# A change to a kernel

A Trainium2 kernel in raw Bass. Each change is traced through the code before it is run; then its result is given, and at the end why.

## The inputs

From the reference program:

~~~python
kernel_name = 'mk_decoder_postln_d1_seqx_r8_e7f242'
~~~

The reference program's inputs, by name, type and shape:

~~~text
x: float32 [32, 128, 128]
ctx_1024: float32 [32, 77, 128]
L0_attn_Wq: float32 [128, 128]
L0_attn_bq: float32 [128]
L0_attn_Wk: float32 [128, 128]
L0_attn_bk: float32 [128]
L0_attn_Wv: float32 [128, 128]
L0_attn_bv: float32 [128]
L0_attn_Wo: float32 [128, 128]
L0_attn_bo: float32 [128]
L0_xattn_W_Q: float32 [16, 128, 64]
L0_xattn_W_K: float32 [16, 128, 64]
L0_xattn_W_V: float32 [16, 128, 64]
L0_xattn_W_O: float32 [1024, 128]
L0_ffn_Wr: float32 [128, 8]
L0_ffn_W1: float32 [8, 128, 512]
L0_ffn_b1: float32 [8, 512]
L0_ffn_W2: float32 [8, 512, 128]
L0_ffn_b2: float32 [8, 128]
~~~

## The kernel

This version passes the check below. Parts that the changes do not touch are left out, as marked.

~~~python
from contextlib import ExitStack
import concourse.bass as bass
from concourse import mybir
ALU = mybir.AluOpType
ACT = mybir.ActivationFunctionType
AX = mybir.AxisListType
F32 = mybir.dt.float32
F32R = mybir.dt.float32r
BF16 = mybir.dt.bfloat16
I32 = mybir.dt.int32
P = 128
B = 32
PAIRS = B // 2
KEYS = 77
HEADS = 16
DK = 64
HK = HEADS * KEYS
CH = -(-HK // P)
HKP = CH * P
E = 8
F = 512
FC = F // P
EPS = 1e-5
SELF_SCALE = 1.0 / 8.0
CROSS_SCALE = 1.0 / 8.0
ROW = P + E
RING_BANKS = 4
VOT_UNITS = [(("VOT", h), "ahead") for h in range(HEADS)]
A_UNITS = [(("A", h), "prep") for h in range(HEADS)]
P2T_UNITS = [[(("P2T", e, g), "cross") for g in range(3)] for e in range(2)]
UNITS = [
# ... lines 32 to 42 left out
SLOT = [{name: k for k, (name, _) in enumerate(units)} for units in UNITS]
LEAD = {"ahead": 2, "prep": 1, "cross": 0, "post": -1}
BY_DVE = (8, 9, 10, 11)
GROUPS = [(0, 4), (4, 8), (8, CH)]
TOKENS = B * P
TOPK = max(4, -(-2 * TOKENS // E))
SB = TOPK // P
NONE = float(TOKENS)
WARM = {"start": 12, "end": 7, "context": 5, ("fold", 0, 0): 3, ("turn", 0, 1): 10, ("turn", 1, 1): 3}
ROUNDS = 15
FOUR = 0x40800000
NBIT = 21
def answer_shift(r):
    return 2 * (ROUNDS - 1 - r) - NBIT
LEFTS = sum(answer_shift(r) > 0 for r in range(ROUNDS))
def shifted_four(r):
    k = answer_shift(r)
    v = FOUR << k & 0xFFFFFFFF if k >= 0 else FOUR >> -k
    return v - (1 << 32) if v >> 31 else v
def clip(n, most):
    return max(0, min(n, most)) if isinstance(n, int) else n
def bank_of(at, name):
    return SLOT[at[1]][name] % RING_BANKS
def step_before(at):
    p, parity, nth = at
    return p - 1, 1 - parity, nth - parity
def active(step, stage):
    return stage is not None and 0 <= step + LEAD[stage] < PAIRS
def fills_before(at, name):
    p, parity, nth = at
    bank = bank_of(at, name)
    steady = not isinstance(p, int)
    first = 2 - parity if steady else p
    total = sum(active(q, stage) for q in range(-2, first) for k, (_, stage) in enumerate(UNITS[q % 2])
                if k % RING_BANKS == bank)
    total += sum(active(first, stage) for k, (_, stage) in enumerate(UNITS[parity][:SLOT[parity][name]])
                 if k % RING_BANKS == bank)
    if steady:
        each = sum(stage is not None and k % RING_BANKS == bank for units in UNITS for k, (_, stage) in enumerate(units))
        total = each * (nth - 1) + total
    return total
def by_act(c):
    return 2 if c == B // 4 - 1 else 4 - (c % 2 == 0)
def wait(eng, sem, count):
    if isinstance(count, int) and count <= 0:
        return
    eng.wait_ge(sem, count)
def wait_apart(eng, sem, count, passed):
    wait(eng, sem, count)
    if not isinstance(count, int):
        eng.sem_inc(passed, 1)
def attention_steps(eng, step):
    def at(p, parity, nth):
        steady = not isinstance(p, int)
        step(p, parity, nth, steady or p + 2 < PAIRS, steady or -1 <= p < PAIRS - 1, steady or 0 <= p < PAIRS,
             steady or p > 0)
    at(-2, 0, -1)
    at(-1, 1, 0)
    at(0, 0, 0)
    with eng.Fori(0, (PAIRS - 4) // 2) as i:
        at(2 * i + 1, 1, i + 1)
        at(2 * i + 2, 0, i + 1)
    for p in range(PAIRS - 3, PAIRS + 1):
        at(p, p % 2, (p + 1) // 2)
def decoder_layer(nc, x, ctx_1024, Wq, bq, Wk, bk, Wv, bv, Wo, bo, W_Q, W_K, W_V, W_O, Wr, W1, b1, W2, b2, out):
    ctx = ExitStack()
    with ctx:
        def sb(name, shape, dt=F32):
            return ctx.enter_context(nc.sbuf_tensor(name, shape, dt))
        def sem(name):
            return ctx.enter_context(nc.semaphore(name))
        PS = ctx.enter_context(nc.psum_tensor("PS", [P, 8, 512], F32))
# ... lines 115 to 124 left out
        xg = shared1[:, :].rearrange("p (b s n) -> p b s n", b=3, s=SB)
# ... lines 126 to 129 left out
        with ExitStack() as attention:
            def part(name, shape, dt=F32):
                return attention.enter_context(nc.sbuf_tensor(name, shape, dt))
# ... lines 133 to 135 left out
        MT = [t[:, 0:HEADS, :] for t in halves]
        NN = [t[:, HEADS:2 * HEADS, :] for t in halves]
        fin = sb("fin", [P, B, P])
        w1 = sb("w1", [P, E, F])
# ... lines 140 to 143 left out
        b2b = sb("b2b", [P, E, P])
# ... lines 145 to 165 left out
        A = shared3[:, :].rearrange("p (b n) -> p b n", b=4)
        hid = shared3[:, 0:FC * TOPK].rearrange("p (c t) -> p c t", c=FC)
        VOT = sb("VOT", [P, 4, HKP])
        VO = [t.rearrange("p (e c d) -> p e c d", e=2, c=CH)
              for t in (VOeven[:, :], shared1[:, 0:2 * HKP])]
        pc = sb("pc", [P, 2, HK])
        onehot = pc[:, :, :].rearrange("p e n -> p (e n)")[:, 0:B * P // 2].bitcast(BF16).rearrange(
            "p (b s) -> p b s", b=B)
        pn = sb("pn", [P, 2, HKP])
        ye = pn[:, :, :].rearrange("p e n -> p (e n)")[:, 0:2 * TOPK].rearrange("p (b s d) -> p b s d", b=2, s=SB)
        pT = sb("pT", [P, 2, HKP])
        xeT = pT[:, 0, 0:TOPK]
# ... lines 178 to 206 left out
        before = sb("before", [P, P], BF16)
# ... lines 208 to 217 left out
        iota = sb("iota", [P, P], I32)
        iotab = sb("iotab", [P, B], I32)
        iotap = sb("iotap", [P, 1], I32)
        pcol = sb("pcol", [P, 1])
        hot8 = sb("hot8", [P, B, SB], BF16)
        tokens = sb("tokens", [P, B, SB, 2], BF16)
        idx = sb("idx", [P, E, SB], I32)
        votflat = VOT[:, :, :].rearrange("p b n -> p (b n)")
        yb = votflat[:, 0:SB * P].rearrange("p (s d) -> p s d", s=SB)
        landed = votflat[:, SB * P:SB * P + TOKENS].rearrange("p (b d) -> p b d", b=B)
        zeros = sb("zeros", [P, 4 * P])
        stf = sb("stf", [P, B, 6])
        mvf = sb("mvf", [P, B, 2])
        vef = sb("vef", [P, B])
        rsf = sb("rsf", [P, B])
        nmf = sb("nmf", [P, B])
        self_in = sem("self_in")
# ... lines 235 to 240 left out
        consts = sem("consts")
# ... lines 242 to 298 left out
        hid_done = sem("hid_done")
        ye_full = sem("ye_full")
        ye_added = sem("ye_added")
        ye_done = sem("ye_done")
        cleared = sem("cleared")
        scattered = [sem(f"scattered{k}") for k in range(2)]
        fin_x = sem("fin_x")
        landed_in = [sem(f"landed_in{c}") for c in range(B // 4)]
        landed_added = sem("landed_added")
        fin_var = sem("fin_var")
        fin_rstd = sem("fin_rstd")
        fin_shifted = sem("fin_shifted")
        fin_done = sem("fin_done")
        fin_pool = sem("fin_pool")
        fin_dve = sem("fin_dve")
        out_done = sem("out_done")
        table = nc.dram_tensor("table", [TOKENS, ROW], F32, kind="Internal").ap()
        spread = [nc.dram_tensor(f"spread{e}", [TOKENS, P], F32, kind="Internal").ap() for e in range(E)]
        x_pairs = x.rearrange("(q e) t d -> q t e d", e=2)
        c_pairs = ctx_1024.rearrange("(q e) s d -> q s e d", e=2)
        def ring_wait_free(eng, at, name):
            wait(eng, free[bank_of(at, name)], fills_before(at, name))
        def ring_wait_full(eng, at, name):
            wait(eng, full[bank_of(at, name)], fills_before(at, name) + 1)
        def ring_wait_copied(eng, at, name):
            wait(eng, free[bank_of(at, name)], fills_before(at, name) + 1)
        HID_BANKS = (5, 6, 0)
        CONSTS = 20 + 2 * (P // E) - 1 + 3
        SETUP = ([("self", 0, 0), ("fold", 0, 0)] + [("turn", w, g) for w in range(2) for g in range(2)]
                 + [("M", 0, g) for g in range(4)] + [("turn", 2, g) for g in range(2)] + [("N", 2, g) for g in range(4)])
        def setup_wait_copied(eng, k):
            if k in DVE_UNITS:
                eng.wait_ge(setup_dve, DVE_UNITS.index(k) + 1)
            else:
                eng.wait_ge(setup_act, ACT_UNITS.index(k) + 1)
        def setup_copy(k, copy):
            kind, w, g = SETUP[k]
# ... lines 336 to 346 left out
        PRODUCTS = [k for k, (kind, _, _) in enumerate(SETUP) if kind in "MN"]
        ACT_UNITS = [k for k in range(len(SETUP)) if k in PRODUCTS or k % 2]
        DVE_UNITS = [k for k in range(len(SETUP)) if k in PRODUCTS or not k % 2]
        block = ctx.enter_context(nc.Block())
        @block.sync
        def _(sp):
            for k, w in enumerate((Wq, Wk, Wv, Wo)):
                sp.dma_start(wself[:, k, :], w).then_inc(self_in, 16)
            for k, w in enumerate((W_Q, W_K)):
                sp.dma_start(wheads[:, k, :].rearrange("m (h k) -> m h k", h=HEADS),
# ... lines 357 to 359 left out
            for k in range(2):
                sp.dma_start(cin[k][:, :, :], c_pairs[k]).then_inc(c_in[k], 16)
            sp.dma_start(won[:, :, :], W_O.rearrange("(c p) o -> p c o", p=P)).then_inc(wo_in, 16)
            sp.dma_start(xin[0][:, :, :], x_pairs[0]).then_inc(x_in[0], 16)
            def load(at, q):
                if not (isinstance(q, int) and q < 2):
                    wait_apart(sp, full[bank_of(step_before(at), "xT")], fills_before(step_before(at), "xT") + 1, passed_sp)
                    wait_apart(sp, xbo_done, at[0] + 2, passed_sp)
                parity = at[1]
                sp.dma_start(xin[1 - parity][:, :, :], x_pairs[q]).then_inc(x_in[1 - parity], 16)
            def load_context(at, q):
                at = step_before(at)
                wait_apart(sp, full[bank_of(at, "cT")], fills_before(at, "cT") + 1, passed_sp)
                for k in range(2):
                    sp.dma_start(cin[k][:, :, :], c_pairs[q + k]).then_inc(c_in[k], 16)
            def store(q, parity):
                wait_apart(sp, x2_done, 2 * q + 2, passed_sp)
                tab = table.rearrange("(q e t) d -> q t e d", e=2, t=P)
                sp.dma_start(tab[q, :, :, 0:P], x2[parity][:, :, :]).then_inc(stored[parity], 16)
            def step(p, parity, nth, ahead, prep, cross, post):
                if not isinstance(p, int) or p + 3 < PAIRS:
                    load((p, parity, nth), p + 3)
                if parity == 1 and (not isinstance(p, int) or p + 3 < PAIRS):
                    load_context((p, parity, nth), p + 3)
                if post:
                    store(p - 1, 1 - parity)
            attention_steps(sp, step)
            sp.dma_start(w1[:, :, :], W1.rearrange("e d f -> d e f")).then_inc(w1_in, 16)
            sp.dma_start(w2[:, :, :, :].rearrange("p e c d -> p (e c) d"),
                         W2.rearrange("e (c p) d -> p (e c) d", p=P)).then_inc(w2_in, 16)
            for k in range(2):
                sp.wait_ge(stored[k], 16 * PAIRS // 2)
            sp.wait_ge(gates_done, 1)
            by_token = table.rearrange("(b t) d -> t b d", t=P)
            sp.dma_start(by_token[:, :, P:ROW], gates[:, :, :]).then_inc(gates_stored, 16)
            sp.dma_start(fin[:, :, :], by_token[:, :, 0:P]).then_inc(fin_x, 16)
            for e in range(E):
                sp.wait_ge(scattered[e % 2], 16 * SB * (e // 2 + 1))
                rows = spread[e].rearrange("(b t) d -> t b d", t=P)
                for c in range(B // 4):
                    if e:
                        sp.wait_ge(landed_added, B // 4 * (e - 1) + c + 1)
                    sp.dma_start(landed[:, 4 * c:4 * c + 4, :], rows[:, 4 * c:4 * c + 4, :]).then_inc(landed_in[c], 16)
            for c in range(B // 4):
                sp.wait_ge(fin_done, sum(by_act(k) for k in range(c + 1)))
                sp.wait_ge(fin_pool, c // 2 + 1)
                if c == B // 4 - 1:
                    sp.wait_ge(fin_dve, 1)
                sp.dma_start(out.rearrange("b t d -> t b d")[:, 4 * c:4 * c + 4, :],
                             fin[:, 4 * c:4 * c + 4, :]).then_inc(out_done, 16)
            sp.wait_ge(gates_stored, 16)
            sp.wait_ge(out_done, 16 * (B // 4))
        def blocks_through(e, n):
            return 2 * e + 1 + (n if e == E - 1 else n // 4)
        def y_bank(e, h, s):
            if e == E - 1:
                return PS[:, (1, 2, 3, 4)[s], h * P:(h + 1) * P]
            return PS[:, 1 + h, s * P:(s + 1) * P]
        @block.gpsimd
        def _(pool):
# ... lines 420 to 426 left out
            pool.memset(pn[:, :, HK:HKP], 0.0).then_inc(consts, 1)
            pool.iota(iota[:, :], [[1, P]], base=0, channel_multiplier=0).then_inc(consts, 1)
            pool.iota(iotab[:, :], [[P, B]], base=0, channel_multiplier=0).then_inc(consts, 1)
            pool.iota(iotap[:, :], [[1, 1]], base=0, channel_multiplier=1).then_inc(consts, 1)
            pool.memset(three[:, 3:4], 0).then_inc(consts, 1)
            pool.iota(three[:, 0:3], [[1, 3]], base=1, channel_multiplier=0).then_inc(consts, 1)
            pool.iota(shifts[:, 0:LEFTS], [[-2, LEFTS]], base=answer_shift(0), channel_multiplier=0).then_inc(consts, 1)
            pool.iota(shifts[:, LEFTS:ROUNDS], [[2, ROUNDS - LEFTS]], base=-answer_shift(LEFTS),
                      channel_multiplier=0).then_inc(consts, 1)
# ... lines 436 to 438 left out
            pool.memset(keep[:, :, :], 1.0).then_inc(consts, 1)
            pool.memset(zeros[:, :], 0.0).then_inc(consts, 1)
            pool.memset(onesb[:, :], 1.0).then_inc(consts, 1)
            pool.wait_ge(consts, 19)
# ... lines 443 to 475 left out
            attention_steps(pool, step)
            def gather(e, first=0, end=SB):
                pool.wait_ge(idx_done, e + 1)
                if e == 0:
                    pool.wait_ge(gates_stored, 16)
                    for k in range(2):
                        pool.wait_ge(stored[k], 16 * PAIRS // 2)
                if e >= 3:
                    pool.wait_ge(ye_done, 2 * (e - 2))
                for h in range(first, end):
                    pool.indirect_dma_start(xg[:, e % 3, h, :], None, table,
                                            bass.IndirectOffsetOnAxis(ap=idx[:, e, h:h + 1], axis=0)
                                            ).then_inc(gathered[e % 3][h], 16)
            def scatter(e):
                if e == 0:
                    pool.wait_ge(cleared, 16 * E)
                for h in range(SB):
                    pool.wait_ge(ye_done, blocks_through(e, h))
                    pool.indirect_dma_start(spread[e], bass.IndirectOffsetOnAxis(ap=idx[:, e, h:h + 1], axis=0),
                                            ye[:, e % 2, h, :], None).then_inc(scattered[e % 2], 16)
            gather(0)
            gather(1)
# ... lines 498 to 504 left out
                    gather(E - 1, SB - 2, SB)
            def fin_last_batch(c):
                pool.wait_ge(fin_rstd, c + 1)
                b = 4 * c + 3
                pool.tensor_scalar(fin[:, b, :], fin[:, b, :], mvf[:, b, 0:1], rsf[:, b:b + 1],
                                   ALU.subtract, ALU.mult).then_inc(fin_pool, 1)
            for c in range(B // 4):
                pool.wait_ge(fin_var, c + 1)
                pool.tensor_tensor(rsf[:, 4 * c:4 * c + 4], vef[:, 4 * c:4 * c + 4],
                                   mhalf[:, 0:1].to_broadcast([P, 4]), ALU.pow).then_inc(fin_rstd, 1)
                if c % 2 == 0:
                    fin_last_batch(c)
        @block.scalar
        def _(act):
# ... lines 519 to 524 left out
            def set_up(dst, src, scale):
                if isinstance(dst, tuple):
                    dst = dst[0]
                act.activation(dst, src, ACT.Copy, scale=scale).then_inc(setup_act, 1)
# ... lines 529 to 531 left out
            def copy(at, name, dst, src):
                ring_wait_full(act, at, name)
                act.activation(dst, src, ACT.Copy).then_inc(free[bank_of(at, name)], 1)
            def step(p, parity, nth, ahead, prep, cross, post):
                at = (p, parity, nth)
                def bank(name):
                    return ring[bank_of(at, name)]
                def heads_copy(first, last):
                    for h in range(first, last):
                        if h in BY_DVE:
                            continue
                        name = ("A" if parity else "VOT", h)
                        copy(at, name, (A if parity else VOT)[:, :, h * KEYS:(h + 1) * KEYS],
                             bank(name)[:, 0:4 * KEYS].rearrange("p (b k) -> p b k", b=4))
                def cross_exp(e):
                    wait(act, s2_free, 2 * p + e + 1)
                    act.activation(pc[:, e, :], pc[:, e, :], ACT.Exp).then_inc(cexp_done, 1)
                def cross_pT(e):
                    for g, (a, b) in enumerate(GROUPS):
                        name = ("P2T", e, g)
                        copy(at, name, pT[:, e, a * P:b * P], bank(name)[:, 0:(b - a) * P])
                def logits_copy():
                    copy(at, "LG", logits[:, bass.ds(2 * (p - 1), 2), :].rearrange("p e n -> p (e n)"),
                         bank("LG")[:, 0:2 * E])
                def vo_copy(pair, e):
                    for g, (a, b) in enumerate(GROUPS):
                        name = ("VO", pair, e, g)
                        copy(at, name, VO[pair][:, e, a:b, :].rearrange("p c d -> p (c d)"), bank(name)[:, 0:(b - a) * P])
                def self_exp():
                    wait(act, snb_done, p + 2)
                    for e in range(2):
                        act.activation(pself[:, e, :], small[:, e * P:(e + 1) * P], ACT.Exp, bias=snb[:, e:e + 1],
                                       scale=SELF_SCALE, accum_out=ssum[:, e:e + 1]).then_inc(sexp_done, 1)
                def self_pT():
                    wait(act, self_full, 4 * (p + 1) + 2)
                    act.activation(pselfT[:, :, :].rearrange("p e t -> p (e t)"), small[:, 0:2 * P],
                                   ACT.Copy).then_inc(self_free, 1)
# ... lines 569 to 623 left out
                    vo_copy(1, 0)
                if prep:
                    wait(act, self_full, 4 * (p + 1) + 4)
                    act.activation(x1T[:, :, :].rearrange("p e t -> p (e t)"), small[:, 0:2 * P],
                                   ACT.Copy).then_inc(self_free, 1)
            act.wait_ge(small_in, 16 * 4)
            act.wait_ge(consts, 19)
            for e in range(E):
                act.dma_start(spread[e].rearrange("(p a r) d -> p a (r d)", p=P, r=4),
                              zeros[:, :].unsqueeze(1).to_broadcast([P, B // 4, 4 * P])).then_inc(cleared, 16)
            attention_steps(act, step)
            act.wait_ge(g_sub, 1)
            act.activation(gates[:, :, :], gates[:, :, :], ACT.Exp).then_inc(g_exp, 1)
            act.wait_ge(late_full, 1)
            act.activation(b1T[:, :], PS[:, 4, 0:E * FC], ACT.Copy).then_inc(late_done, 1)
            act.activation(group[:, :], PS[:, 4, P:2 * P], ACT.Copy).then_inc(late_done, 1)
            act.wait_ge(late_full, 3)
            act.activation(b2b[:, :, :].rearrange("p (a b) d -> p a (b d)", a=2), PS[:, 5:7, :],
                           ACT.Copy).then_inc(late_done, 1)
            def copy_rows(e, h):
                act.wait_ge(xeT_full, 2 * e + h + 1)
                act.activation(xeT[:, 512 * h:512 * h + 512], PS[:, 3 + h, :], ACT.Copy).then_inc(xeT_done, 1)
            for e in range(E):
                copy_rows(e, 0)
                if 0 < e < E - 1:
                    copy_rows(e, 1)
                for n in range(2 * FC):
                    h, c = divmod(n, FC)
                    if e in (0, E - 1) and n == FC:
                        copy_rows(e, 1)
                    act.wait_ge(hid_full, 2 * FC * e + n + 1)
                    act.activation(hid[:, c, 512 * h:512 * h + 512], PS[:, HID_BANKS[(2 * FC * e + n) % 3], :], ACT.Gelu,
                                   bias=b1T[:, FC * e + c:FC * e + c + 1]).then_inc(hid_done, 1)
            for c in range(B // 4):
                act.wait_ge(fin_shifted, c + 1)
                for b in range(4 * c, 4 * c + by_act(c)):
                    act.activation(fin[:, b, :], fin[:, b, :], ACT.Identity, bias=nmf[:, b:b + 1],
                                   scale=rsf[:, b:b + 1]).then_inc(fin_done, 1)
        @block.vector
        def _(dve):
# ... lines 664 to 675 left out
            def set_up(dst, src, scale):
                if isinstance(dst, tuple):
                    dve.scalar_tensor_tensor(out=dst[1], in0=src, scalar=scale, in1=dst[0].bitcast(F32),
                                             op0=ALU.mult, op1=ALU.subtract).then_inc(setup_dve, 1)
                else:
                    dve.tensor_copy(dst, src).then_inc(setup_dve, 1)
            for k in DVE_UNITS:
                dve.wait_ge(setup_full, k + 1)
                if k in PRODUCTS:
                    dve.wait_ge(setup_act, ACT_UNITS.index(k) + 1)
                setup_copy(k, set_up)
            def step(p, parity, nth, ahead, prep, cross, post):
                def second_norm(q, e, par, earlier):
                    wait(dve, rstd2, 2 * q + e + 1)
                    wait(dve, stored[par], 16 * earlier)
                    dve.tensor_scalar(x2[par][:, e, :], r2[:, e, :], mv2[:, e, 0:1], rs2[:, e:e + 1],
                                      ALU.subtract, ALU.mult).then_inc(x2_done, 1)
                def cross_max(e):
                    wait(dve, s2_full, 2 * p + e + 1)
                    s = PS[:, 0:3, :].rearrange("p a b -> p (a b)")[:, 0:HK].rearrange("p (h k) -> p h k", h=HEADS)
                    dve.tensor_reduce(cmax[:, e, :], s, AX.X, ALU.max).then_inc(cmax_done, 1)
                def cross_sub(e):
                    wait(dve, cmax_done, 2 * p + e + 1)
                    s = PS[:, 0:3, :].rearrange("p a b -> p (a b)")[:, 0:HK].rearrange("p (h k) -> p h k", h=HEADS)
                    dve.tensor_tensor(pc[:, e, :].rearrange("p (h k) -> p h k", h=HEADS), s,
                                      cmax[:, e, :].unsqueeze(2).to_broadcast([P, HEADS, KEYS]),
                                      ALU.subtract).then_inc(s2_free, 1)
                def cross_sum(e):
                    wait(dve, cexp_done, 2 * p + e + 1)
                    dve.tensor_reduce(csum[:, e, :], pc[:, e, :].rearrange("p (h k) -> p h k", h=HEADS), AX.X,
                                      ALU.add).then_inc(csum_done, 1)
                    wait(dve, csum_done, 2 * p + e + 1)
                    dve.reciprocal(crcp[:, e, :], csum[:, e, :]).then_inc(crcp_done, 1)
                at = (p, parity, nth)
                def second_stats(e):
                    name = ("AV2", e)
                    ring_wait_full(dve, at, name)
                    dve.tensor_tensor(r2[:, e, :], ring[bank_of(at, name)][:, 0:P], x1[parity][:, e, :],
                                      ALU.add).then_inc(free[bank_of(at, name)], 1)
                    ring_wait_copied(dve, at, name)
                    dve.bn_stats(st2[:, e, :], r2[:, e, :]).then_inc(ln2_steps, 1)
                    wait_apart(dve, ln2_steps, 4 * p + 2 * e + 1, passed_dve)
                    dve.bn_aggr(mv2[:, e, :], st2[:, e, :]).then_inc(ln2_steps, 1)
                    wait(dve, ln2_steps, 4 * p + 2 * e + 2)
                    dve.tensor_scalar(ve2[:, e:e + 1], mv2[:, e, 1:2], EPS, None, ALU.add).then_inc(var2, 1)
# ... lines 721 to 742 left out
                def heads_copy(first, last):
                    for h in range(first, last):
                        if h not in BY_DVE:
                            continue
                        name = ("A" if parity else "VOT", h)
                        ring_wait_full(dve, at, name)
                        dve.tensor_copy((A if parity else VOT)[:, :, h * KEYS:(h + 1) * KEYS],
                                        ring[bank_of(at, name)][:, 0:4 * KEYS].rearrange("p (b k) -> p b k", b=4)
                                        ).then_inc(free[bank_of(at, name)], 1)
# ... lines 752 to 793 left out
            links = [1]
            def link(i):
                links[0] += 1
                i.then_inc(chain, 1)
                dve.wait_ge(chain, links[0])
            ring_wait_copied(dve, (PAIRS, 0, PAIRS // 2), "LG")
            link(dve.tensor_reduce(gmax[:, :], logits[:, :, :], AX.X, ALU.max))
            dve.tensor_tensor(gates[:, :, :], logits[:, :, :], gmax[:, :].unsqueeze(2).to_broadcast([P, B, E]),
# ... lines 802 to 827 left out
            link(dve.tensor_copy(thrb[:, :], PS[:, 1, 8:8 + E]))
            g = gates[:, :, :].rearrange("p b e -> p e b")
            t = thrb[:, :].unsqueeze(2).to_broadcast([P, E, B])
            dve.tensor_tensor(taken[:, :, 0, :], g, t, ALU.is_gt)
            dve.tensor_tensor(taken[:, :, 1, :], g, t, ALU.is_equal).then_inc(taken_done, 1)
            dve.wait_ge(prefix_full, 1)
            def slots(a, z):
                flat = "p e a b -> p (e a b)"
                part = slice(2 * B * a, 2 * B * z)
                link(dve.tensor_tensor_scan(totals[:, part], keep[:, :, :].rearrange("p n b -> p (n b)")[:, part],
                                            PS[:, 3, part], 0.0, ALU.mult, ALU.add))
                link(dve.tensor_tensor(slot2[:, a:z, :, :].rearrange(flat), PS[:, 2, part], totals[:, part], ALU.add))
                link(dve.scalar_tensor_tensor(out=slot[:, a:z, :, :].rearrange(flat),
                                              in0=slot2[:, a:z, :, :].rearrange(flat), scalar=-NONE,
                                              in1=taken[:, a:z, :, :].rearrange(flat), op0=ALU.add, op1=ALU.mult))
                link(dve.scalar_tensor_tensor(out=sloti[:, a:z, :], in0=slot[:, a:z, 0, :], scalar=NONE,
                                              in1=slot[:, a:z, 1, :], op0=ALU.add, op1=ALU.add))
                dve.tensor_scalar(slotlo[:, a:z, :], sloti[:, a:z, :], P - 1, None, ALU.bitwise_and)
                link(dve.tensor_scalar(slothi[:, a:z, :], sloti[:, a:z, :], 7, None, ALU.logical_shift_right))
            def one_hots(e):
# ... lines 848 to 850 left out
                                       iota[:, 0:SB].unsqueeze(1).to_broadcast([P, B, SB]), ALU.is_equal))
                dve.tensor_tensor(tokens[:, :, :, 0], hot8[:, :, :],
                                  iotab[:, :].unsqueeze(2).to_broadcast([P, B, SB]), ALU.mult)
                dve.tensor_scalar(tokens[:, :, :, 1], hot8[:, :, :], pcol[:, 0:1], None, ALU.mult).then_inc(tokens_done, 1)
                for q in range(4):
                    b = B // 4 * q
                    dve.tensor_tensor(onehot[:, b:b + B // 4, :], iota[:, :].unsqueeze(1).to_broadcast([P, B // 4, P]),
                                      slotlo[:, e, b:b + B // 4].unsqueeze(2).to_broadcast([P, B // 4, P]),
                                      ALU.is_equal).then_inc(onehot_done, 1)
            def make_idx(e):
                dve.wait_ge(list_full, e + 1)
                with nc.allow_low_precision(reason="numbers of tokens are whole and below 2 ** 24"):
                    dve.tensor_reduce(idx[:, e, :], PS[:, 7, 0:2 * SB].rearrange("p (s a) -> p s a", a=2), AX.X,
                                      ALU.add).then_inc(idx_done, 1)
            def last_results():
                e = E - 1
                dve.wait_ge(scattered[e % 2], 16 * SB * (e // 2))
                for n in range(SB):
                    dve.wait_ge(ye_full, blocks_through(e, n))
                    dve.tensor_tensor(yb[:, n, :], y_bank(e, n // 4, n % 4), b2b[:, e, :], ALU.add).then_inc(ye_added, 1)
                    dve.wait_ge(ye_added, blocks_through(e, n))
                    dve.wait_ge(gathered[e % 3][n], 16 * (e // 3 + 1))
                    dve.tensor_scalar(ye[:, e % 2, n, :], yb[:, n, :], xg[:, e % 3, n, P + e:P + e + 1], None,
                                      ALU.mult).then_inc(ye_done, 1)
            def results(e, h):
                if e >= 2:
                    dve.wait_ge(scattered[e % 2], 16 * SB * (e // 2))
                dve.wait_ge(ye_full, 2 * e + h + 1)
                dve.tensor_tensor(yb[:, 4 * h:4 * h + 4, :], PS[:, 1 + h, :].rearrange("p (s d) -> p s d", d=P),
                                  b2b[:, e:e + 1, :].to_broadcast([P, 4, P]), ALU.add).then_inc(ye_added, 1)
                dve.wait_ge(ye_added, 2 * e + h + 1)
                for s in range(4 * h, 4 * h + 4):
                    dve.wait_ge(gathered[e % 3][s], 16 * (e // 3 + 1))
                dve.tensor_tensor(ye[:, e % 2, 4 * h:4 * h + 4, :], yb[:, 4 * h:4 * h + 4, :],
                                  xg[:, e % 3, 4 * h:4 * h + 4, P + e:P + e + 1].to_broadcast([P, 4, P]),
                                  ALU.mult).then_inc(ye_done, 1)
            def add_landed(e, first, last):
                if e == 0 and first == 0:
                    dve.wait_ge(fin_x, 16)
                for c in range(first, last):
                    dve.wait_ge(landed_in[c], 16 * (e + 1))
                    if e:
                        dve.wait_ge(landed_added, B // 4 * (e - 1) + c + 1)
                    dve.tensor_tensor(fin[:, 4 * c:4 * c + 4, :], fin[:, 4 * c:4 * c + 4, :],
                                      landed[:, 4 * c:4 * c + 4, :], ALU.add).then_inc(landed_added, 1)
            slots(0, 1)
            one_hots(0)
# ... lines 898 to 915 left out
            add_landed(E - 2, 0, B // 4)
            def fin_shift(c):
                dve.wait_ge(fin_rstd, c + 1)
                dve.scalar_tensor_tensor(out=nmf[:, 4 * c:4 * c + 4],
                                         in0=mvf[:, 4 * c:4 * c + 4, 0:1].rearrange("p b a -> p (b a)"), scalar=-1.0,
                                         in1=rsf[:, 4 * c:4 * c + 4], op0=ALU.mult, op1=ALU.mult).then_inc(fin_shifted, 1)
            add_landed(E - 1, 0, 1)
            for c in range(B // 4):
                if c + 1 < B // 4:
                    add_landed(E - 1, c + 1, c + 2)
                dve.wait_ge(landed_added, B // 4 * (E - 1) + c + 1)
                for b in range(4 * c, 4 * c + 4):
                    i = dve.bn_stats(stf[:, b, :], fin[:, b, :])
                link(i)
                for b in range(4 * c, 4 * c + 4):
                    i = dve.bn_aggr(mvf[:, b, :], stf[:, b, :])
                link(i)
                dve.tensor_scalar(vef[:, 4 * c:4 * c + 4], mvf[:, 4 * c:4 * c + 4, 1:2].rearrange("p b a -> p (b a)"), EPS,
                                  None, ALU.add).then_inc(fin_var, 1)
                if c:
                    fin_shift(c - 1)
# ... lines 937 to 942 left out
        def _(pe):
            pe.wait_ge(consts, 2)
            def keep_warm(n, bank=7):
                for _ in range(n):
                    pe.matmul(PS[:, bank, 0:P], ones[:, :], ones[:, :], start=True, stop=True)
            keep_warm(WARM["start"])
            pe.wait_ge(consts, 4)
            for k, (kind, w, g) in enumerate(SETUP):
# ... lines 951 to 969 left out
                else:
                    for w in ((0, 1) if kind == "M" else (2,)):
                        setup_wait_copied(pe, SETUP.index(("turn", w, g // 2)))
                    if kind == "N" and g == 0:
                        pe.wait_ge(wo_in, 16)
# ... lines 975 to 990 left out
                def unit(name):
                    ring_wait_free(pe, at, name)
                    return ring[bank_of(at, name)]
                def done(i, name):
                    i.then_inc(full[bank_of(at, name)], 1)
                def heads(first, last):
                    for h in range(first, last):
                        name = ("A" if parity else "VOT", h)
                        w = MT if parity else NN
                        bank = unit(name)
                        for n, (a, b) in enumerate(((0, 0), (0, 1), (1, 0))):
                            i = pe.matmul(bank[:, 0:4 * KEYS], w[a][:, h, :], cT[b][:, :],
                                          start=(n == 0), stop=(n == 2))
                        done(i, name)
                def cross_scores(e):
                    wait(pe, s2_free, 2 * p + e)
                    for n in range(3):
                        a, b = n * 512, min((n + 1) * 512, HK)
                        i = pe.matmul(PS[:, n, 0:b - a], x1T[:, e, :], A[:, 2 * parity + e, a:b], start=True, stop=True)
                    i.then_inc(s2_full, 1)
                def cross_pT(e):
                    wait(pe, pn_done, 2 * p + e + 1)
                    for g, (a, b) in enumerate(GROUPS):
                        name = ("P2T", e, g)
                        bank = unit(name)
                        for c in range(a, b):
                            i = pe.transpose(bank[:, (c - a) * P:(c - a + 1) * P], pn[:, e, c * P:(c + 1) * P], ident[:, :])
                        done(i, name)
                def cross_out(e):
                    name = ("AV2", e)
                    bank = unit(name)
                    ring_wait_copied(pe, at, ("P2T", e, 2))
                    for c in range(CH):
                        i = pe.matmul(bank[:, 0:P], pT[:, e, c * P:(c + 1) * P], VO[parity][:, e, c, :],
                                      start=(c == 0), stop=(c == CH - 1))
                    done(i, name)
                def vo_transposes(pair, e):
                    for g, (a, b) in enumerate(GROUPS):
                        name = ("VO", pair, e, g)
                        bank = unit(name)
                        for c in range(a, b):
                            i = pe.transpose(bank[:, (c - a) * P:(c - a + 1) * P],
                                             VOT[:, 2 * pair + e, c * P:(c + 1) * P], ident[:, :])
                        done(i, name)
                def router():
                    bank = unit("LG")
                    ring_wait_copied(pe, at, "x2T")
                    for e in range(2):
                        i = pe.matmul(bank[:, e * E:(e + 1) * E], x2T[:, e, :], wr[:, :], start=True, stop=True)
                    done(i, "LG")
                def x_transposes():
                    wait(pe, x_in[parity], 16 * (nth + 2 - parity))
                    bank = unit("xT")
                    for e in range(2):
                        i = pe.transpose(bank[:, e * P:(e + 1) * P], xin[parity][:, e, :], ident[:, :])
                    done(i, "xT")
                def self_scores():
                    wait(pe, self_free, 3 * (p + 1))
                    ring_wait_copied(pe, at, "QK")
                    for e in range(2):
                        i = pe.matmul(small[:, e * P:(e + 1) * P], qT[:, e, :], kT[:, e, :], start=True, stop=True)
                    i.then_inc(self_full, 1)
                def self_transposes():
                    wait(pe, sexp_done, 2 * (p + 1) + 2)
                    for e in range(2):
                        i = pe.transpose(small[:, e * P:(e + 1) * P], pself[:, e, :], ident[:, :])
                    i.then_inc(self_full, 1)
                def self_values():
                    wait(pe, self_free, 3 * (p + 1) + 1)
                    for e in range(2):
                        i = pe.matmul(small[:, e * P:(e + 1) * P], pselfT[:, e, :], vs[:, e, :], start=True, stop=True)
                    i.then_inc(self_full, 1)
# ... lines 1063 to 1176 left out
            def make_list(e):
                pe.wait_ge(tokens_done, e + 1)
                if e:
                    pe.wait_ge(idx_done, e)
                for b in range(B):
                    if b % (B // 4) == 0:
                        pe.wait_ge(onehot_done, 4 * e + b // (B // 4) + 1)
                    i = pe.matmul(PS[:, 7, 0:2 * SB], onehot[:, b, :], tokens[:, b, :, :].rearrange("p s a -> p (s a)"),
                                  start=(b == 0), stop=(b == B - 1))
                i.then_inc(list_full, 1)
            def transpose_rows(e, h):
                if e:
                    pe.wait_ge(xeT_done, 2 * (e - 1) + h + 1)
                for s in range(4):
                    pe.wait_ge(gathered[e % 3][4 * h + s], 16 * (e // 3 + 1))
                    i = pe.transpose(PS[:, 3 + h, s * P:(s + 1) * P], xg[:, e % 3, 4 * h + s, 0:P], ident[:, :])
                i.then_inc(xeT_full, 1)
            def hidden(e, h):
                pe.wait_ge(xeT_done, 2 * e + h + 1)
                for c in range(FC):
                    k = 2 * FC * e + FC * h + c
                    if k >= 3:
                        pe.wait_ge(hid_done, k - 2)
                    pe.matmul(PS[:, HID_BANKS[k % 3], :], w1[:, e, c * P:(c + 1) * P], xeT[:, 512 * h:512 * h + 512],
                              start=True, stop=True).then_inc(hid_full, 1)
            def second_layer(e, h):
                if e < E - 1:
                    pe.wait_ge(hid_done, 2 * FC * e + FC * (h + 1))
                if e == E - 1:
                    pe.wait_ge(ye_added, 2 * e)
                elif e:
                    pe.wait_ge(ye_added, 2 * (e - 1) + h + 1)
                for s in range(4):
                    if e == E - 1 and h:
                        pe.wait_ge(ye_added, blocks_through(e, s))
                    if e == E - 1 and s == 2:
                        pe.wait_ge(xeT_done, 2 * (e + 1))
                    for c in range(FC):
                        if e == E - 1 and s == 0:
                            pe.wait_ge(hid_done, 2 * FC * e + FC * h + c + 1)
                        i = pe.matmul(y_bank(e, h, s), hid[:, c, (4 * h + s) * P:(4 * h + s + 1) * P],
                                      w2[:, e, c, :], start=(c == 0), stop=(c == FC - 1))
                    if e == E - 1:
                        i.then_inc(ye_full, 1)
                if e < E - 1:
                    i.then_inc(ye_full, 1)
# ... lines 1223 to 1247 left out
_INS = ["x", "ctx_1024", "L0_attn_Wq", "L0_attn_bq", "L0_attn_Wk", "L0_attn_bk", "L0_attn_Wv", "L0_attn_bv",
        "L0_attn_Wo", "L0_attn_bo", "L0_xattn_W_Q", "L0_xattn_W_K", "L0_xattn_W_V", "L0_xattn_W_O",
        "L0_ffn_Wr", "L0_ffn_W1", "L0_ffn_b1", "L0_ffn_W2", "L0_ffn_b2"]
def kernel(**inputs):
# ... lines 1252 to 1257 left out
    for name in _INS:
        a = _np.ascontiguousarray(inputs[name])
        arrays[f"in_{name}"] = a
        args.append(nc.dram_tensor(f"in_{name}", a.shape, _mybir.dt.from_np(a.dtype), kind="ExternalInput").ap())
    args.append(nc.dram_tensor("out_x", (B, P, P), F32, kind="ExternalOutput").ap())
# ... lines 1263 to 1266 left out
~~~

## The check

Each version is built for the chip and then run in the instruction-level simulator with its race detector on. The run must end, and the outputs must be finite and agree with the reference within bounds. A version can fail by a data race, a semaphore race, a deadlock, NaN or inf, wrong values, a read of memory that it has not written, or a refusal by the build. The simulator fills memory that was never written with NaN and refuses most reads of bytes that still belong to an earlier tile. The race detector takes semaphore waits and drains, with what follows from them, as order. Queue order serves between TensorE's matmuls and transposes, except in the row-tile case below; on another engine it does not order a compute instruction's write after an earlier compute instruction's read, whatever the distance. It also counts as data races, when nothing orders them, two engines on one PSUM bank and 32-partition quadrant, reads included; two matmuls from different row tiles of one tiling mode into one bank and quadrant; and two Pool instructions in which different Q7 cores both read or both write the same 16 partitions, the cores being counted from each operand's start partition. A wait on an engine's compute instruction covers its earlier compute instructions. Most reads of SBUF or PSUM bytes last written under another tensor's name are refused, padding included.

## Change 1, to the kernel above

~~~diff
--- before.py
+++ after.py
@@ -48,6 +48,7 @@
 TOPK = max(4, -(-2 * TOKENS // E))
 SB = TOPK // P
 NONE = float(TOKENS)
+LAST_BY_POOL = (1, 3, 5)
 WARM = {"start": 12, "end": 7, "context": 5, ("fold", 0, 0): 3, ("turn", 0, 1): 10, ("turn", 1, 1): 3}
 ROUNDS = 15
 FOUR = 0x40800000
@@ -223,9 +224,8 @@
         tokens = sb("tokens", [P, B, SB, 2], BF16)
         idx = sb("idx", [P, E, SB], I32)
         votflat = VOT[:, :, :].rearrange("p b n -> p (b n)")
-        yb = votflat[:, 0:SB * P].rearrange("p (s d) -> p s d", s=SB)
-        landed = votflat[:, SB * P:SB * P + TOKENS].rearrange("p (b d) -> p b d", b=B)
-        zeros = sb("zeros", [P, 4 * P])
+        landed = votflat[:, 0:TOKENS].rearrange("p (b d) -> p b d", b=B)
+        zeros = sb("zeros", [P, 2 * P])
         stf = sb("stf", [P, B, 6])
         mvf = sb("mvf", [P, B, 2])
         vef = sb("vef", [P, B])
@@ -305,6 +305,7 @@
         fin_x = sem("fin_x")
         landed_in = [sem(f"landed_in{c}") for c in range(B // 4)]
         landed_added = sem("landed_added")
+        last_by_pool = sem("last_by_pool")
         fin_var = sem("fin_var")
         fin_rstd = sem("fin_rstd")
         fin_shifted = sem("fin_shifted")
@@ -314,6 +315,7 @@
         out_done = sem("out_done")
         table = nc.dram_tensor("table", [TOKENS, ROW], F32, kind="Internal").ap()
         spread = [nc.dram_tensor(f"spread{e}", [TOKENS, P], F32, kind="Internal").ap() for e in range(E)]
+        to_clear = [t.rearrange("(q p e) d -> q p (e d)", q=PAIRS, p=P) for t in spread]
         x_pairs = x.rearrange("(q e) t d -> q t e d", e=2)
         c_pairs = ctx_1024.rearrange("(q e) s d -> q s e d", e=2)
         def ring_wait_free(eng, at, name):
@@ -322,7 +324,7 @@
             wait(eng, full[bank_of(at, name)], fills_before(at, name) + 1)
         def ring_wait_copied(eng, at, name):
             wait(eng, free[bank_of(at, name)], fills_before(at, name) + 1)
-        HID_BANKS = (5, 6, 0)
+        HID_BANKS = (5, 6)
         CONSTS = 20 + 2 * (P // E) - 1 + 3
         SETUP = ([("self", 0, 0), ("fold", 0, 0)] + [("turn", w, g) for w in range(2) for g in range(2)]
                  + [("M", 0, g) for g in range(4)] + [("turn", 2, g) for g in range(2)] + [("N", 2, g) for g in range(4)])
@@ -372,6 +374,9 @@
                 wait_apart(sp, full[bank_of(at, "cT")], fills_before(at, "cT") + 1, passed_sp)
                 for k in range(2):
                     sp.dma_start(cin[k][:, :, :], c_pairs[q + k]).then_inc(c_in[k], 16)
+            def clear(q):
+                for e in range(E):
+                    sp.dma_start(to_clear[e][q], zeros[:, :]).then_inc(cleared, 16)
             def store(q, parity):
                 wait_apart(sp, x2_done, 2 * q + 2, passed_sp)
                 tab = table.rearrange("(q e t) d -> q t e d", e=2, t=P)
@@ -381,8 +386,11 @@
                     load((p, parity, nth), p + 3)
                 if parity == 1 and (not isinstance(p, int) or p + 3 < PAIRS):
                     load_context((p, parity, nth), p + 3)
+                if cross:
+                    clear(p)
                 if post:
                     store(p - 1, 1 - parity)
+            sp.wait_ge(consts, 20)
             attention_steps(sp, step)
             sp.dma_start(w1[:, :, :], W1.rearrange("e d f -> d e f")).then_inc(w1_in, 16)
             sp.dma_start(w2[:, :, :, :].rearrange("p e c d -> p (e c) d"),
@@ -488,7 +496,7 @@
                                             ).then_inc(gathered[e % 3][h], 16)
             def scatter(e):
                 if e == 0:
-                    pool.wait_ge(cleared, 16 * E)
+                    pool.wait_ge(cleared, 16 * E * PAIRS)
                 for h in range(SB):
                     pool.wait_ge(ye_done, blocks_through(e, h))
                     pool.indirect_dma_start(spread[e], bass.IndirectOffsetOnAxis(ap=idx[:, e, h:h + 1], axis=0),
@@ -508,7 +516,15 @@
                 b = 4 * c + 3
                 pool.tensor_scalar(fin[:, b, :], fin[:, b, :], mvf[:, b, 0:1], rsf[:, b:b + 1],
                                    ALU.subtract, ALU.mult).then_inc(fin_pool, 1)
+            def add_last(c):
+                pool.wait_ge(landed_added, B // 4 * (E - 1))
+                pool.wait_ge(landed_in[c], 16 * E)
+                pool.tensor_tensor(fin[:, 4 * c:4 * c + 4, :], fin[:, 4 * c:4 * c + 4, :],
+                                   landed[:, 4 * c:4 * c + 4, :], ALU.add).then_inc(last_by_pool, 1)
+            add_last(LAST_BY_POOL[0])
             for c in range(B // 4):
+                if c and c - 1 in LAST_BY_POOL[:-1]:
+                    add_last(LAST_BY_POOL[LAST_BY_POOL.index(c - 1) + 1])
                 pool.wait_ge(fin_var, c + 1)
                 pool.tensor_tensor(rsf[:, 4 * c:4 * c + 4], vef[:, 4 * c:4 * c + 4],
                                    mhalf[:, 0:1].to_broadcast([P, 4]), ALU.pow).then_inc(fin_rstd, 1)
@@ -627,10 +643,6 @@
                     act.activation(x1T[:, :, :].rearrange("p e t -> p (e t)"), small[:, 0:2 * P],
                                    ACT.Copy).then_inc(self_free, 1)
             act.wait_ge(small_in, 16 * 4)
-            act.wait_ge(consts, 19)
-            for e in range(E):
-                act.dma_start(spread[e].rearrange("(p a r) d -> p a (r d)", p=P, r=4),
-                              zeros[:, :].unsqueeze(1).to_broadcast([P, B // 4, 4 * P])).then_inc(cleared, 16)
             attention_steps(act, step)
             act.wait_ge(g_sub, 1)
             act.activation(gates[:, :, :], gates[:, :, :], ACT.Exp).then_inc(g_exp, 1)
@@ -652,7 +664,7 @@
                     if e in (0, E - 1) and n == FC:
                         copy_rows(e, 1)
                     act.wait_ge(hid_full, 2 * FC * e + n + 1)
-                    act.activation(hid[:, c, 512 * h:512 * h + 512], PS[:, HID_BANKS[(2 * FC * e + n) % 3], :], ACT.Gelu,
+                    act.activation(hid[:, c, 512 * h:512 * h + 512], PS[:, HID_BANKS[(2 * FC * e + n) % len(HID_BANKS)], :], ACT.Gelu,
                                    bias=b1T[:, FC * e + c:FC * e + c + 1]).then_inc(hid_done, 1)
             for c in range(B // 4):
                 act.wait_ge(fin_shifted, c + 1)
@@ -831,6 +843,8 @@
             dve.tensor_tensor(taken[:, :, 0, :], g, t, ALU.is_gt)
             dve.tensor_tensor(taken[:, :, 1, :], g, t, ALU.is_equal).then_inc(taken_done, 1)
             dve.wait_ge(prefix_full, 1)
+            columns = PS[:, 0, 2 * P:3 * P].bitcast(I32)
+            link(dve.tensor_copy(columns, iota[:, :]))
             def slots(a, z):
                 flat = "p e a b -> p (e a b)"
                 part = slice(2 * B * a, 2 * B * z)
@@ -854,7 +868,7 @@
                 dve.tensor_scalar(tokens[:, :, :, 1], hot8[:, :, :], pcol[:, 0:1], None, ALU.mult).then_inc(tokens_done, 1)
                 for q in range(4):
                     b = B // 4 * q
-                    dve.tensor_tensor(onehot[:, b:b + B // 4, :], iota[:, :].unsqueeze(1).to_broadcast([P, B // 4, P]),
+                    dve.tensor_tensor(onehot[:, b:b + B // 4, :], columns.unsqueeze(1).to_broadcast([P, B // 4, P]),
                                       slotlo[:, e, b:b + B // 4].unsqueeze(2).to_broadcast([P, B // 4, P]),
                                       ALU.is_equal).then_inc(onehot_done, 1)
             def make_idx(e):
@@ -867,21 +881,22 @@
                 dve.wait_ge(scattered[e % 2], 16 * SB * (e // 2))
                 for n in range(SB):
                     dve.wait_ge(ye_full, blocks_through(e, n))
-                    dve.tensor_tensor(yb[:, n, :], y_bank(e, n // 4, n % 4), b2b[:, e, :], ALU.add).then_inc(ye_added, 1)
+                    y = y_bank(e, n // 4, n % 4)
+                    dve.tensor_tensor(y, y, b2b[:, e, :], ALU.add).then_inc(ye_added, 1)
                     dve.wait_ge(ye_added, blocks_through(e, n))
                     dve.wait_ge(gathered[e % 3][n], 16 * (e // 3 + 1))
-                    dve.tensor_scalar(ye[:, e % 2, n, :], yb[:, n, :], xg[:, e % 3, n, P + e:P + e + 1], None,
+                    dve.tensor_scalar(ye[:, e % 2, n, :], y, xg[:, e % 3, n, P + e:P + e + 1], None,
                                       ALU.mult).then_inc(ye_done, 1)
             def results(e, h):
                 if e >= 2:
                     dve.wait_ge(scattered[e % 2], 16 * SB * (e // 2))
                 dve.wait_ge(ye_full, 2 * e + h + 1)
-                dve.tensor_tensor(yb[:, 4 * h:4 * h + 4, :], PS[:, 1 + h, :].rearrange("p (s d) -> p s d", d=P),
-                                  b2b[:, e:e + 1, :].to_broadcast([P, 4, P]), ALU.add).then_inc(ye_added, 1)
+                y = PS[:, 1 + h, :].rearrange("p (s d) -> p s d", d=P)
+                dve.tensor_tensor(y, y, b2b[:, e:e + 1, :].to_broadcast([P, 4, P]), ALU.add).then_inc(ye_added, 1)
                 dve.wait_ge(ye_added, 2 * e + h + 1)
                 for s in range(4 * h, 4 * h + 4):
                     dve.wait_ge(gathered[e % 3][s], 16 * (e // 3 + 1))
-                dve.tensor_tensor(ye[:, e % 2, 4 * h:4 * h + 4, :], yb[:, 4 * h:4 * h + 4, :],
+                dve.tensor_tensor(ye[:, e % 2, 4 * h:4 * h + 4, :], y,
                                   xg[:, e % 3, 4 * h:4 * h + 4, P + e:P + e + 1].to_broadcast([P, 4, P]),
                                   ALU.mult).then_inc(ye_done, 1)
             def add_landed(e, first, last):
@@ -919,11 +934,14 @@
                 dve.scalar_tensor_tensor(out=nmf[:, 4 * c:4 * c + 4],
                                          in0=mvf[:, 4 * c:4 * c + 4, 0:1].rearrange("p b a -> p (b a)"), scalar=-1.0,
                                          in1=rsf[:, 4 * c:4 * c + 4], op0=ALU.mult, op1=ALU.mult).then_inc(fin_shifted, 1)
-            add_landed(E - 1, 0, 1)
+            dve.wait_ge(landed_added, B // 4 * (E - 1))
             for c in range(B // 4):
-                if c + 1 < B // 4:
-                    add_landed(E - 1, c + 1, c + 2)
-                dve.wait_ge(landed_added, B // 4 * (E - 1) + c + 1)
+                if c in LAST_BY_POOL:
+                    dve.wait_ge(last_by_pool, LAST_BY_POOL.index(c) + 1)
+                else:
+                    dve.wait_ge(landed_in[c], 16 * E)
+                    link(dve.tensor_tensor(fin[:, 4 * c:4 * c + 4, :], fin[:, 4 * c:4 * c + 4, :],
+                                           landed[:, 4 * c:4 * c + 4, :], ALU.add))
                 for b in range(4 * c, 4 * c + 4):
                     i = dve.bn_stats(stf[:, b, :], fin[:, b, :])
                 link(i)
@@ -1195,20 +1213,20 @@
                 pe.wait_ge(xeT_done, 2 * e + h + 1)
                 for c in range(FC):
                     k = 2 * FC * e + FC * h + c
-                    if k >= 3:
-                        pe.wait_ge(hid_done, k - 2)
-                    pe.matmul(PS[:, HID_BANKS[k % 3], :], w1[:, e, c * P:(c + 1) * P], xeT[:, 512 * h:512 * h + 512],
+                    if k >= len(HID_BANKS):
+                        pe.wait_ge(hid_done, k - len(HID_BANKS) + 1)
+                    pe.matmul(PS[:, HID_BANKS[k % len(HID_BANKS)], :], w1[:, e, c * P:(c + 1) * P], xeT[:, 512 * h:512 * h + 512],
                               start=True, stop=True).then_inc(hid_full, 1)
             def second_layer(e, h):
                 if e < E - 1:
                     pe.wait_ge(hid_done, 2 * FC * e + FC * (h + 1))
                 if e == E - 1:
-                    pe.wait_ge(ye_added, 2 * e)
+                    pe.wait_ge(ye_done, 2 * e)
                 elif e:
-                    pe.wait_ge(ye_added, 2 * (e - 1) + h + 1)
+                    pe.wait_ge(ye_done, 2 * (e - 1) + h + 1)
                 for s in range(4):
                     if e == E - 1 and h:
-                        pe.wait_ge(ye_added, blocks_through(e, s))
+                        pe.wait_ge(ye_done, blocks_through(e, s))
                     if e == E - 1 and s == 2:
                         pe.wait_ge(xeT_done, 2 * (e + 1))
                     for c in range(FC):
~~~

### Trace

1. The hunks in order.
- `LAST_BY_POOL = (1, 3, 5)` is added.
- `yb` goes; `landed` moves from column 1024 to column 0 of `VOT`; `zeros` shrinks to `[P, 256]`.
- Semaphore `last_by_pool` and the view `to_clear` are new.
- `HID_BANKS` drops PSUM bank 0.
- SP gains `clear(q)`, called under `cross`, after `sp.wait_ge(consts, 20)`.
- `scatter(0)` waits `cleared` for `16 * E * PAIRS`.
- Pool gains `add_last`, interleaved with the `pow` loop.
- ACT loses `wait_ge(consts, 19)` and the clearing DMAs; its Gelu takes the ring length.
- DVE copies `iota` into bank 0 columns 256:384 and `onehot` reads it there.
- `results` and `last_results` add the bias in place in PSUM.
- The DVE tail adds only c = 0, 2, 4, 6, 7.
- PE changes its hidden-bank wait and waits on `ye_done` instead of `ye_added`.

2. Views. `VOT` is [P, 4, HKP] with HK = 16·77 = 1232, CH = 10, HKP = 1280, so 5120 elements. `landed` takes 0:4096, inside. TOPK = 2·4096/8 = 1024 and SB = 8, so the old `yb` was the first 1024; it is gone from every printed use. `to_clear`: 4096 rows = 16·128·2, so each q is [128, 256], matching `zeros[:, :]`. Every row of `spread` is covered once by q = 0..15.

3. Does `clear` run exactly 16 times? Steps are -2, -1, 0, then `Fori` with 6 trips giving p = 1..12, then 13..16. `cross` is false at -2, -1 and 16, true at 0 and at 13..15, and true in the loop. That is 16 calls of 8 DMAs, 128·16 = 2048 = `16 * E * PAIRS`. The loop index feeds `to_clear[e][q]` the same way `x_pairs[q]` takes one. `cleared` has a single wait, at the full total, so the Trainium skill's warning about partial DMA counts does not bite. Scatters follow that wait, and SP reads `spread` only behind `scattered`; the writes are ordered.

4. Is `zeros` written before SP reads it? The old ACT DMAs of `zeros` waited at 19, and Pool itself does `pool.wait_ge(consts, 19)` right after `zeros` and `onesb`. Twenty implies nineteen. `CONSTS = 20 + 31 + 3 = 54`, so 20 is reachable. Which instruction posts the 20th lies in lines 443 to 475, left out; the leading constant 20 fits one instruction after Pool's wait. No printed line has another engine increment `consts`.

5. What rested on ACT's removed `wait_ge(consts, 19)`? Printed ACT work reads PSUM, `pc`, `snb`, `gates`, `b1T`, `fin`, `nmf`, `rsf`, none a Pool constant. A transitive reader could be PE on the `VOT` pad columns 1232:1280 in `vo_transposes`; the writer of that pad and PE's waits beyond `consts` 2 and 4 are in left-out lines. `VOT` heads 8 to 11 also come through DVE, whose opening waits (664 to 675) are left out. This remains an unclosed possibility, not a fault.

6. `columns`: the copy is int32 into 4-byte PSUM words on DVE, legal by the Trainium skill's PSUM page (4-byte writes). `onehot` then takes one PSUM input and one SBUF input, also within that page's limit of one PSUM tensor. Values 0..127 are exact. `link` waits on `chain` before any read.

7. Does another engine touch bank 0 while DVE uses it? Earlier PE users include `cross_scores` and possibly threshold work; DVE has passed `prefix_full`, a PE increment covering earlier PE instructions. Later printed PE writes: hidden in 5 and 6, `y_bank` in 1 to 4, `transpose_rows` in 3 and 4, `make_list` in 7. ACT reads 3 to 6. `keep_warm` defaults to bank 7; its late calls are left out. Dropping bank 0 from `HID_BANKS` is the line that frees it for the rest of the kernel.

8. Hidden ring of two. k = 0, 1 need no `hid_done`; k = 2 waits 1; k = 34 waits 33; k = 63 waits 62. Gelu k-2, which reads the same bank, is thereby finished. ACT uses `(2 * FC * e + n) % len(HID_BANKS)` with the same k. Can it deadlock at e = 0, where ACT does `copy_rows(0, 1)` at n = 4? `hidden(0, 0)` needs Gelus 0 and 1 only, before that copy; `hidden(0, 1)` already waits `xeT_done`. No circle.

9. In-place results, e < 7. DVE waits `ye_full` 2e+h+1, writes bank 1+h, waits `ye_added`, multiplies from that bank and increments `ye_done`. PE rewrites bank 1+h only after `ye_done` 2(e-1)+h+1. For e = 3, h = 1 that is 6, exactly the increment of `results(2, 1)`. Reads and bank both are protected; the old `ye_added` would not have covered the multiply.

10. Last expert. PE enters each half behind `ye_done` 14, so for the first half banks 1 and 2 are quiet; s = 2 waits `xeT_done` 16 before bank 3. With h = 1, s = 0 waits `blocks_through(7, 0)` = 15, the multiply of n = 0; s = 3 waits 18, the multiply of n = 3. DVE on n = 4 waits `ye_full` 19, which is PE's fifth block. PE and DVE therefore alternate per bank.

11. Does waiting on `ye_done` close a circle? Beyond `ye_added` it needs only `gathered` of the same expert, which PE's `transpose_rows` already waited for; the `scattered` wait precedes both. None arises.

12. Tail, Pool against DVE. `add_last(1)` waits `landed_added` 56 and `landed_in[1]` 128. SP's last loads need at most 8·6+8 = 56, supplied by `add_landed(E - 2, ...)`. Pool order: add 1, pow 0, batch 3, pow 1, add 3, pow 2, batch 11, pow 3, add 5, pow 4 and on. DVE: c = 0 own add; c = 1 waits `last_by_pool` 1; c = 2 ends with `fin_shift(1)` needing pow 1, available; c = 3 waits 2, available after pow 1; c = 5 waits 3, available after pow 3, which needs only `fin_var` 4. No cycle.

13. Is `fin` raced? Pool's adds touch batches 4..7, 12..15, 20..23; `fin_last_batch` touches 3, 11, 19, 27. DVE reads Pool's chunks after `last_by_pool`; ACT follows `fin_shifted`, issued by DVE after that wait. DVE's own adds pass through `link` before `bn_stats`. Pool's adds are SBUF only, all starting at partition 0, so the core split agrees. This is closed by the `last_by_pool` wait.

14. Weighing. The riskiest new access is `columns` in bank 0, closed on the printed lines by `prefix_full` and the two-bank `HID_BANKS`. The residual risk is the removed ACT wait and the 20th `consts` increment, both resting on left-out lines. No printed line yields a failure, so the forecast is a pass.

Verdict before the run: it passes the check (chance of passing: 81 in 100).

### Result

The version passed the check. It also gave the right result on a Trainium2 chip.

## Why change 1 passed

A near version failed with a data race:

~~~text
PsumBankConflict: PSUM bank conflict (core 0): PE WRITE(PS) and the earlier DVE READ(PS) both use PSUM bank 1, partitions 0-31, and nothing orders them: the earlier instruction is DVE instruction #835 and engine PE is only synchronized with DVE instructions through #834.
[cut]
~~~

From that version to this one:

~~~diff
--- before.py
+++ after.py
@@ -1227,5 +1227,5 @@
                 for s in range(4):
                     if e == E - 1 and h:
-                        pe.wait_ge(ye_added, blocks_through(e, s))
+                        pe.wait_ge(ye_done, blocks_through(e, s))
                     if e == E - 1 and s == 2:
                         pe.wait_ge(xeT_done, 2 * (e + 1))
~~~

The easiest place to break is the last expert. `y_bank(E - 1, h, s)` puts block s of both halves in the same bank, `(1, 2, 3, 4)[s]`: half 0 in columns 0:128, half 1 in columns 128:256. The old multiply read `yb` in SBUF, so the bank was finished with once the bias add had incremented `ye_added`. Now `y` stays in PSUM and DVE reads the bank twice, in the add and then in the multiply that increments `ye_done`.

The line that keeps it right is `pe.wait_ge(ye_done, blocks_through(e, s))`. For e = 7, s = 0 it waits for 15, the multiply of n = 0.

The near version waited there for `ye_added`, which is 15 after the add alone. Its message has PE writing bank 1 while synchronized with DVE only through #834, with #835 reading: likely the add and the multiply of n = 0.

The deciding rule is the checker's: two engines on one PSUM bank and 32-partition quadrant need an order. The Trainium skill's PSUM page says the same of the chip, disjoint columns included, so different column ranges are no defence. The earlier experts get the same protection from `pe.wait_ge(ye_done, 2 * (e - 1) + h + 1)`; a version weakened there was not run.

The trace in hindsight. The forecast was right. Step 10 decided it: 15 for s = 0 and 18 for s = 3 recount as 2·7 + 1 + s, and it names the multiply as what PE must wait for. Step 9 gives the same reason for the earlier experts. 

Step 14 ranks `columns` as the riskiest access, whereas the near run failed at the wait of step 10. Steps 4, 5 and 7 rested partly on left-out lines: the 20th `consts` increment, the removed ACT wait and the late `keep_warm` calls. The passing run shows no fault from any of them in the simulator.

To carry over. When an SBUF intermediate is replaced by an in-place PSUM update, check that every wait guarding reuse of that bank counts the new last reader, including writes to other columns of the same bank.
